# A change to a kernel

A Trainium2 kernel in raw Bass. Each change is traced through the code before it is run; then its result is given, and at the end why.

## The inputs

The reference program's inputs, by name, type and shape:

~~~text
x: float32 [16, 128, 512]
ctx_1024: float32 [16, 128, 256]
fside_BxSx2_0: float32 [16, 128, 2]
L0_xattn_Wq: float32 [512, 512]
L0_xattn_Wkv: float32 [256, 1024]
L0_xattn_Wout: float32 [512, 512]
L0_xattn_bout: float32 [512]
L0_ffn_gate_w: float32 [16, 512]
L0_ffn_bias: float32 [16]
L0_ffn_shared_w1: float32 [352, 512]
L0_ffn_shared_w3: float32 [352, 512]
L0_ffn_shared_w2: float32 [512, 352]
L0_ffn_w1: float32 [16, 352, 512]
L0_ffn_w3: float32 [16, 352, 512]
L0_ffn_w2: float32 [16, 512, 352]
~~~

## The kernel

This version passes the check below. Parts that the changes do not touch are left out, as marked.

~~~python
from contextlib import ExitStack
from math import pi
import concourse.bass as bass
from concourse import mybir
F32 = mybir.dt.float32
F16 = mybir.dt.float16
U32 = mybir.dt.uint32
I32 = mybir.dt.int32
ACT = mybir.ActivationFunctionType
ALU = mybir.AluOpType
AX_X = mybir.AxisListType.X
P = 128
B = 16
DIM, CTX_DIM = 512, 256
KC, KCC = DIM // P, CTX_DIM // P
HEADS, HD = 32, 16
PAIRS = HEADS // 2
STACK = 4 * HD
VW = HD + 1
CH = 4
NCH = HEADS // CH
HALF = HEADS // 2
RING = 4
PLACED = 8
SUB = 2
COUNTED, TABLED = 3, 10
ROT = HD // 2
E, TOPK = 16, 2
INNER = 352
W13 = 2 * INNER
ICH = [(0, P), (P, P), (2 * P, INNER - 2 * P)]
T = B * P
GROUPS = B * TOPK
LEAST = (T * TOPK) // (SUB * P)
TILES = LEAST + E - 1
SUBS = SUB * TILES
SHARED = B // SUB
EPS = 1e-5
SCALE = HD ** -0.5
W_SCALE = 2.0 ** 8
ROUND = float(3 << 22)
class TileSems:
    def __init__(self, sem):
        self.xe_loaded = [sem(f"xe_loaded{n}") for n in range(2)]
        self.xe_gathered = [sem(f"xe_gathered{n}") for n in range(2)]
        self.xeT_done = sem("xeT_done")
# ... lines 47 to 54 left out
        self.y_done = sem("y_done")
        self.y_ready = sem("y_ready")
def build(nc, x, ctxT, pos, wq, wkv, wo, bout, gateT, gbias, s13, s2, e13, e2, out):
    with ExitStack() as stack:
        def sb(name, shape, dt=F32):
            return stack.enter_context(nc.sbuf_tensor(name, shape, dt))
        def ps(name, shape, dt=F32):
            return stack.enter_context(nc.psum_tensor(name, shape, dt))
        def sem(name):
            return stack.enter_context(nc.semaphore(name))
        xn2_dram = nc.dram_tensor("xn2_dram", [T, 2 * DIM], F16, kind="Internal").ap()
        stream = sb("stream", [P, B, DIM])
# ... lines 67 to 78 left out
        before = sb("before", [P, P], F16)
# ... lines 80 to 150 left out
        w13 = sb("w13", [P, 2, KC, W13])
        w2 = sb("w2", [P, 2, len(ICH), DIM])
# ... lines 153 to 159 left out
        def split_in(words):
            at = words.bitcast(F16)
            return (at[:, 0:2 * KC * W13].rearrange("p (a c n) -> p a c n", a=2, c=KC),
                    at[:, 2 * KC * W13:].rearrange("p (a c n) -> p a c n", a=2, c=len(ICH)))
        split = {0: split_in(used_twice[:, 0:each]), 1: split_in(used_twice[:, each:2 * each]),
                 "shared": split_in(used_twice_too[:, 0:each])}
        xe = sb("xe", [P, 2, 2, DIM], F16)
# ... lines 167 to 207 left out
        xn2_stored = sem("xn2_stored"); gate_done = sem("gate_done"); logits_kept = sem("logits_kept")
# ... lines 209 to 212 left out
        w13_loaded = [sem(f"w13_loaded{n}") for n in range(2)]
        w2_loaded = [sem(f"w2_loaded{n}") for n in range(2)]
# ... lines 215 to 217 left out
        sems = TileSems(sem)
        out_stored = sem("out_stored"); y_added = sem("y_added")
        x_t = x.rearrange("b p d -> p b d")
        block = stack.enter_context(nc.Block())
        def later(b, n):
            return not isinstance(b, int) or b >= n
        def pipeline(body, eng, first, last, loop_from, loops, ahead=()):
            def step(b, par):
                def on(d, part, *args):
                    if isinstance(b, int) and b + d == 0 and part in ahead:
                        return
                    if not isinstance(b, int) or 0 <= b + d < B:
                        part(b + d, (par + d) % 2, *args)
                body(b, on)
# ... lines 232 to 238 left out
        def tile_count(eng):
            eng.wait_ge(experts_known, 3)
            return eng.value_load(tiles_in_use[0:1, 0:1], min_val=LEAST, max_val=TILES)
        def pairs(body, eng, ahead=None, halves=False):
            kinds = ["shared"] * SHARED + ["routed"] * TILES + [None] * 2
            parts = [(u,) for u in range(SUB)] if halves else [()]
            def one(*args):
                for part in parts:
                    if ahead:
                        ahead(*args, *part)
                    body(*args, *part)
            def two(r, base):
                for u in range(2):
                    one(r * 2 + (base + u), u, ["routed"] * 3)
            def one_if_used(j, *args):
                for part in parts:
                    if ahead and args[-1][2]:
                        with eng.If(count > j + (1 - SHARED)):
                            ahead(j, *args, *part)
                    body(j, *args, *part)
            def some_if_used(pairs_of):
                first, rest = pairs_of[0], pairs_of[1:]
                with eng.If(count > first[0] - SHARED):
                    one_if_used(*first)
                    if rest:
                        some_if_used(rest)
            for j in range(SHARED + 2):
                one(j, j % 2, kinds[j:j + 3])
            with eng.Fori(0, (LEAST - 4) // 2) as r:
                two(r, SHARED + 2)
            count = tile_count(eng)
            done = SHARED + LEAST - 2
            with eng.Fori(0, (TILES - 1 - LEAST) // 2) as r:
                some_if_used([(r * 2 + (done + u), u, ["routed"] * 3) for u in range(2)])
            some_if_used([(j, j % 2, kinds[j:j + 3]) for j in range(SHARED + TILES - 3, SHARED + TILES)])
            return count
        def split_no(j):
            return j - (SHARED - 2)
        assert SHARED % 2 == 0 and LEAST % 2 == 0 and TILES % 2 == 1
        @block.sync
        def _(sp):
            sp.nop().then_inc(xn2_stored, 16)
            sp.dma_start(stream[:, 0:1, :], x_t[:, 0:1, :]).then_inc(x_early, 16)
            sp.dma_start(wkv_in, wkv.rearrange("(c p) n -> p c n", p=P)).then_inc(w_kv, 16)
# ... lines 283 to 292 left out
            def store_xn2(b, par):
                sp.wait_ge(xn2_lo, b + 1)
                sp.wait_ge(xn2_stored, b * 16 + 16)
                sp.dma_start(xn2_dram[bass.ds(b * P, P)], xn2_parts[:, par].rearrange("p a d -> p (a d)")).then_inc(xn2_stored, 16)
            def load_ctx(b, half):
                if later(b, 2):
                    sp.wait_ge(ctx_lo, b - 1)
                sp.wait_ge(ctx_loaded, b * 16)
                sp.dma_start(ctx_sb[:, half], ctxT[bass.ds(b, 1)].rearrange("o (c p) t -> p (o c) t", p=P)).then_inc(ctx_loaded, 16)
            def step(b, on):
                on(4, load_ctx)
                if isinstance(b, int) and b == B:
                    sp.wait_ge(xn2_stored, 3 * 16)
                    for n in range(2):
                        sp.dma_start(xe[:, n].rearrange("p a d -> p (a d)"), xn2_dram[n * P:(n + 1) * P]).then_inc(sems.xe_loaded[n], 16)
                on(-1, store_xn2)
            load_ctx(2, 0)
            load_ctx(3, 1)
            sp.wait_ge(w_lo, KCC + 2 * KC)
            sp.dma_start(w13[:, 0], s13.rearrange("(c p) n -> p c n", p=P)).then_inc(w_shared, 16)
            sp.dma_start(w2[:, 0, 0:2, :], s2[0:2 * P].rearrange("(c p) n -> p c n", p=P)).then_inc(w_shared, 16)
            sp.dma_start(w2[0:ICH[2][1], 0, 2, :], s2[2 * P:INNER]).then_inc(w_shared, 16)
            pipeline(step, sp, 0, B, 2, (B - 6) // 2)
            sp.wait_ge(xn2_stored, B * 16 + 16)
            def expert_of(j, kept):
                e = sp.value_load(tile_expert_i[0:1, bass.ds(j - SHARED, 1)], min_val=0, max_val=E - 1)
                new = {"cond": sp.value_load(tile_new[0:1, bass.ds(j - SHARED, 1)], min_val=0, max_val=1)} if kept else {}
                return e, new
            def load_weights(j, par):
                e, new = expert_of(j, True)
                done = split_no(j - 2)
                sp.wait_ge(lo13, done * KC)
                sp.dma_start(w13[:, par], e13[bass.ds(e, 1)].rearrange("o (c p) n -> p (o c) n", p=P), **new).then_inc(w13_loaded[par], 16)
                sp.wait_ge(lo2, done * len(ICH))
                sp.dma_start(w2[:, par, 0:2, :], e2[bass.ds(e, 1), 0:2 * P].rearrange("o (c p) n -> p (o c) n", p=P), **new).then_inc(w2_loaded[par], 16)
                sp.dma_start(w2[0:ICH[2][1], par, 2, :], e2[bass.ds(e, 1), 2 * P:INNER].rearrange("o p n -> (o p) n"), **new).then_inc(w2_loaded[par], 16)
            FIRST = SHARED // 2
            def first_weights(n):
                for par in range(2):
                    piece = n - (FIRST + par) * SUB
                    if piece not in range(3):
                        continue
                    if piece == 0:
                        sp.wait_ge(experts_known, 3)
                    e, _ = expert_of(SHARED + par, False)
                    if piece < 2:
                        sp.wait_ge(lo13, KC)
                        c = piece * KC // 2
                        sp.dma_start(w13[:, par, c:c + KC // 2], e13[bass.ds(e, 1), c * P:(c + KC // 2) * P].rearrange("o (c p) n -> p (o c) n", p=P)).then_inc(w13_loaded[par], 16)
                    else:
                        sp.wait_ge(lo2, len(ICH))
                        sp.dma_start(w2[:, par, 0:2, :], e2[bass.ds(e, 1), 0:2 * P].rearrange("o (c p) n -> p (o c) n", p=P)).then_inc(w2_loaded[par], 16)
                        sp.dma_start(w2[0:ICH[2][1], par, 2, :], e2[bass.ds(e, 1), 2 * P:INNER].rearrange("o p n -> (o p) n")).then_inc(w2_loaded[par], 16)
            def load_rows(n, u):
                sp.wait_ge(sems.xeT_done, n - 1)
                sp.dma_start(xe[:, u].rearrange("p a d -> p (a d)"), xn2_dram[n * P:(n + 1) * P]).then_inc(sems.xe_loaded[u], 16)
            def ahead(j, par, kinds):
                if kinds[0] == "routed" and kinds[2]:
                    load_weights(j + 2, par)
            def pair(j, par, kinds):
                if kinds[0] == "shared":
                    for u in range(SUB):
                        n = j * SUB + u
                        if kinds[1] == "shared":
                            load_rows(n + 2, u)
                        first_weights(n)
                        sp.wait_ge(sems.y_ready, n + 1)
                        sp.dma_start(out[n * P:(n + 1) * P], stream[:, n, :]).then_inc(out_stored, 16)
            sp.dma_start(out[T:T + P], stream[:, 0, :]).then_inc(out_stored, 16)
            pairs(pair, sp, ahead=ahead)
            sp.wait_ge(out_stored, (B + 1) * 16)
        @block.tensor
        def _(pe):
            def transpose_rows(rows, done):
                for c in range(KC):
                    mm = pe.transpose(p_tr[:, c, :], rows[:, c * P:(c + 1) * P], ident[:])
                mm.then_inc(done, 1)
            def xn_transpose(b, par):
                pe.wait_ge(ln1_step, b * 4 + 4)
                if later(b, 1):
                    pe.wait_ge(xnT_lo, b)
                if later(b, 3):
                    pe.wait_ge(logits_kept, b - 2)
                transpose_rows(xn, xnT_done)
            PARTS = [(0, 0), (0, 1), (1, 0)]
            def product(to, rows, w, c, last):
                for r_part, w_part in PARTS:
                    mm = pe.matmul(to, rows[:, r_part, c, :], w[:, w_part, c, :],
                                   start=(c == 0 and r_part + w_part == 0), stop=(c == last and r_part == 1))
                return mm
            def project_q(b, par, c):
                if c == 0:
                    pe.wait_ge(xnT_lo, b + 1)
                    if later(b, 1):
                        pe.wait_ge(q_ready, b)
                    else:
                        pe.wait_ge(w_lo, KCC + KC)
                mm = product(p_qk[:, 0:DIM], xnT, wq16, c, KC - 1)
                if c == KC - 1:
                    mm.then_inc(q_done, 1)
            def project_k(b, par, c):
                if c == 0:
                    pe.wait_ge(ctx_lo, b + 1)
                    if later(b, 1):
                        pe.wait_ge(k_ready, b)
                    else:
                        pe.wait_ge(w_lo, KCC)
                mm = product(p_qk[:, DIM:2 * DIM], ctx16[:, par], wkv16[:, :, :, 0:DIM], c, KCC - 1)
                if c == KCC - 1:
                    mm.then_inc(k_done, 1)
            def project_v(b, par, c):
                if c == 0:
                    pe.wait_ge(ctx_lo, b + 1)
                    if later(b, 2):
                        pe.wait_ge(ln2_step, b * 5 - 9)
                    elif later(b, 1):
                        pe.wait_ge(vlo_ready, b)
                mm = product(p_v[:], ctx16[:, par], wkv16[:, :, :, DIM:2 * DIM], c, KCC - 1)
                if c == KCC - 1:
                    mm.then_inc(v_done, 1)
            def stack_transpose(b, par, g):
# ... lines 414 to 419 left out
                elif g == 2:
                    pe.wait_ge(kT_ready[0], b * 2 + 2)
                else:
                    pe.wait_ge(qT_ready, b * 2 + 2)
                for n in range(8):
# ... lines 425 to 443 left out
            def negmax_transpose(b, par):
                pe.wait_ge(max_ready, b * NCH + NCH)
                pe.wait_ge(kT_ready[1], b * 2 + 2)
                pe.transpose(p_st[:, 0, :], negmax[:], ident16[:]).then_inc(negT_done, 1)
            def shifted_scores(b, par, c):
                if c == 0:
                    pe.wait_ge(negT_ready, b + 1)
                if c >= 2:
                    pe.wait_ge(phi_ready, b * NCH + c - 1)
                for n in range(CH):
                    h = CH * c + n
                    to = p_sc[c % 2][:, n * P:(n + 1) * P]
                    pe.matmul(to, kT[:, h // 2, h % 2, :], qT[:, h // 2, :], start=True, stop=False)
                    mm = pe.matmul(to, ident16[:, h:h + 1].broadcast_to([P, P]), negmaxT[:], start=False, stop=True)
                mm.then_inc(shifted, 1)
# ... lines 459 to 474 left out
            def attn_transpose(b, par):
                pe.wait_ge(attn_ready, b * 2 + 2)
                last_xn = B if isinstance(b, int) and b + 3 > B else b + 3
                pe.wait_ge(xnT_lo, last_xn)
                if isinstance(b, int) and b + 3 > B:
                    pe.wait_ge(logits_kept, b)
                transpose_rows(attn, attnT_done)
# ... lines 482 to 493 left out
            def xn2_transpose(b, par):
                pe.wait_ge(ln2_step, b * 5 + 5)
                pe.wait_ge(attnT_lo, b + 1)
                transpose_rows(xn2[:, par], xn2T_done)
            def gate_logits(b, par):
                pe.wait_ge(xn2T_ready, b + 1)
                for c in range(KC):
                    mm = pe.matmul(p_tr[:, 0, 0:E], xn2T[:, c, :], gate_sb[:, c, :], start=(c == 0), stop=(c == KC - 1))
                mm.then_inc(gate_done, 1)
# ... lines 503 to 554 left out
            def rows_transpose(n, u, j, kind):
                if kind == "shared":
                    pe.wait_ge(sems.xe_loaded[u], j * 16 + 16)
                else:
                    pe.wait_ge(sems.xe_gathered[u], (j - (SHARED - 1)) * 16)
                for a in range(2):
                    for c in range(KC):
                        mm = pe.transpose(p_xT[:, a, c, :], xe[:, u, a, c * P:(c + 1) * P], ident16[:])
                mm.then_inc(sems.xeT_done, 1)
            def gate_up(n, u, j, par, kind):
                pe.wait_ge(sems.xeT_ready, n + 1)
                if kind == "routed":
                    pe.wait_ge(lo13, split_no(j) * KC)
                w = split["shared" if kind == "shared" else par][0]
                for p_out, at, done in ((p_g, 0, sems.g_done), (p_u, INNER, sems.u_done)):
                    for c in range(KC):
                        for x_part, w_part in PARTS:
                            mm = pe.matmul(p_out, xeT[:, u, x_part, c, :], w[:, w_part, c, at:at + INNER],
                                           start=(c == 0 and x_part + w_part == 0), stop=(c == KC - 1 and x_part == 1))
                    mm.then_inc(done, 1)
            def hidden_transpose(n):
                pe.wait_ge(sems.hidden_ready, n + 1)
                for c in range(len(ICH)):
                    mm = pe.transpose(p_hT[:, c * P:(c + 1) * P], hidden[:, c * P:(c + 1) * P], ident[:])
                mm.then_inc(sems.hT_done, 1)
            def down(n, u, j, par, kind):
# ... lines 581 to 584 left out
                if kind == "routed":
                    pe.wait_ge(lo2, split_no(j) * len(ICH))
                w = split["shared" if kind == "shared" else par][1]
                for c, (i, k) in enumerate(ICH):
# ... lines 589 to 592 left out
            def count():
                pe.wait_ge(masks_ready, 1)
                pe.matmul(p_st32[:], before[:], mask16[:].rearrange("p g e -> p (g e)"), start=True, stop=False)
                for g in range(GROUPS - 1):
                    rest = GROUPS - 1 - g
                    pe.matmul(p_rank[:, g + 1:GROUPS, :], ones16[:],
                              mask16[:, g:g + 1, :].broadcast_to([P, rest, E]),
                              start=False, stop=(g == GROUPS - 2))
                for g in range(GROUPS):
                    mm = pe.matmul(p_total, ones16[:], mask16[:, g, :], start=(g == 0), stop=(g == GROUPS - 1))
                mm.then_inc(counted, 1)
            def place():
                pe.wait_ge(placed, GROUPS // PLACED + 1)
                for g in range(GROUPS):
                    pe.matmul(p_table, row_is[:, g, :], number_at[:, g].rearrange("p k t -> p (k t)"), start=(g == 0), stop=False)
                    mm = pe.matmul(p_table[:, SUBS:2 * SUBS], row_is[:, g, :], gate_lo_at[:, g, :], start=False, stop=(g == GROUPS - 1))
                mm.then_inc(table_made, 1)
            def pair(j, par, kinds):
                for u in range(SUB):
                    n = j * SUB + u
                    hidden_transpose(n)
                    if u == 0:
                        gate_up(n + 1, 1, j, par, kinds[0])
                    elif kinds[1]:
                        gate_up(n + 1, 0, j + 1, 1 - par, kinds[1])
                    if kinds[1]:
                        rows_transpose(n + 2, u, j + 1, kinds[1])
                    down(n, u, j, par, kinds[0])
                    if kinds[0] == "shared":
                        if n == COUNTED:
                            count()
                        if n == TABLED:
                            place()
# ... lines 626 to 630 left out
            rows_transpose(1, 1, 0, "shared")
            pe.wait_ge(lo13, KC)
            pe.wait_ge(lo2, len(ICH))
            gate_up(0, 0, 0, 0, "shared")
            pairs(pair, pe)
        @block.scalar
        def _(act):
            def xnT_copy(b, par):
                act.wait_ge(xnT_done, b + 1)
                if later(b, 1):
                    act.wait_ge(q_done, b)
                act.copy(xnT[:, 0], p_tr[:]).then_inc(xnT_hi, 1)
            def q_copy(b, par):
                act.wait_ge(q_done, b + 1)
                if later(b, 1):
                    act.wait_ge(rot_step, b * 2 - 1)
                    act.wait_ge(swapped, b * 2)
                act.activation(qk[:, 0:DIM], p_qk[:, 0:DIM], ACT.Copy, scale=1 / W_SCALE).then_inc(q_ready, 1)
            def k_copy(b, par):
                act.wait_ge(k_done, b + 1)
                if later(b, 1):
                    act.wait_ge(rot_step, b * 2 - 1)
                    act.wait_ge(swapped, b * 2)
                act.activation(qk[:, DIM:2 * DIM], p_qk[:, DIM:2 * DIM], ACT.Copy, scale=1 / W_SCALE).then_inc(k_ready, 1)
            def vhi_copy(b, par):
                act.wait_ge(v_done, b + 1)
                if later(b, 2):
                    act.wait_ge(pv_done, b * NCH - NCH)
                act.activation(vhi[:, par, :, 0:HD], p_v[:].rearrange("p (h d) -> p h d", d=HD), ACT.Copy, scale=1 / W_SCALE).then_inc(vhi_ready, 1)
            def hi_copy(b, par):
                act.wait_ge(rot_step, b * 2 + 2)
                if later(b, 1):
                    act.wait_ge(st_done, b * 4)
                act.copy(parts[:, :, 0:HD], rot[:].rearrange("p (h d) -> p h d", d=HD)).then_inc(hi_ready, 1)
            def qT_copy(b, par, half):
                act.wait_ge(st_done, b * 4 + (2 * half + 1))
                if later(b, 1):
                    act.wait_ge(shifted, b * NCH)
                act.copy(qT[:, 8 * half:8 * half + 8, :], p_st[:]).then_inc(qT_ready, 1)
            def kT_copy(b, par):
                act.wait_ge(st_done, b * 4 + 4)
                for a in range(2):
                    rows = slice(a * STACK, (a + 1) * STACK)
                    act.copy(kT[rows, 8:16, a, :], p_st[rows]).then_inc(kT_ready[1], 1)
            def exp(b, par, c):
                act.wait_ge(shifted, b * NCH + c + 1)
                if later(b, 1) or c >= RING:
                    act.wait_ge(plo_ready, b * NCH + c + 1 - RING)
                act.activation(prob[:, c % RING, :], p_sc[c % 2][:], ACT.Exp, scale=SCALE).then_inc(exp_ready, 1)
                if later(b, 1) or c >= RING:
                    act.wait_ge(pv_done, b * NCH + c + 1 - RING)
                act.activation(phi[:, c % RING, :], p_sc[c % 2][:], ACT.Exp, scale=SCALE).then_inc(phi_ready, 1)
            def attnT_copy(b, par):
                act.wait_ge(attnT_done, b + 1)
                if later(b, 1):
                    act.wait_ge(wo_done, b)
                act.copy(attnT[:, 0], p_tr[:]).then_inc(attnT_hi, 1)
            def xn2T_copy(b, par):
                act.wait_ge(xn2T_done, b + 1)
                act.copy(xn2T[:], p_tr[:]).then_inc(xn2T_ready, 1)
            def xn2_high(b, par):
                act.wait_ge(ln2_step, b * 5 + 5)
                if later(b, 1):
                    act.wait_ge(xn2_stored, b * 16)
                act.copy(xn2_parts[:, par, 0], xn2[:, par]).then_inc(xn2_hi, 1)
            def ctx_high(b, par):
                act.wait_ge(ctx_loaded, b * 16 + 16)
                if later(b, 2):
                    act.wait_ge(k_done, b - 1)
                    act.wait_ge(v_done, b - 1)
                act.copy(ctx16[:, par, 0], ctx_sb[:, par]).then_inc(ctx_hi, 1)
            def weights_high(to, rows, chunks, loaded):
                act.wait_ge(loaded, 16)
                for c in range(chunks):
                    act.activation(to[:, 0, c], rows[:, c], ACT.Copy, scale=W_SCALE).then_inc(w_hi, 1)
            def split_shared():
                act.wait_ge(w_shared, 3 * 16)
                act.wait_ge(shifted, B * NCH)
                for c in range(KC):
                    act.activation(split["shared"][0][:, 0, c], w13[:, 0, c], ACT.Copy, scale=W_SCALE).then_inc(hi13, 1)
                for c, (i, k) in enumerate(ICH):
                    act.activation(split["shared"][1][0:k, 0, c], w2[0:k, 0, c], ACT.Copy, scale=W_SCALE).then_inc(hi2, 1)
            def keep_logits(b, par):
                act.wait_ge(gate_done, b + 1)
                act.copy(logits[:, bass.ds(b, 1), :], p_tr[:, 0:1, 0:E]).then_inc(logits_kept, 1)
            weights_high(wkv16, wkv_in, KCC, w_kv)
            ctx_high(0, 0)
# ... lines 718 to 744 left out
                on(1, exp, 0)
                if isinstance(b, int) and b == B - 1:
                    split_shared()
                if isinstance(b, int) and b == -2:
                    weights_high(wo16, wo_in, KC, w_o)
            pipeline(step, act, -3, B, 2, (B - 5) // 2, ahead=[ctx_high, xnT_copy])
            act.wait_ge(logits_kept, B)
            act.activation(score[:], logits[:], ACT.Exp, scale=-1.0).then_inc(gate_exp, 1)
            def xeT_copy(n, u):
                act.wait_ge(sems.xeT_done, n + 1)
                if later(n, 2):
                    act.wait_ge(sems.u_done, n - 1)
                act.copy(xeT[:, u], p_xT).then_inc(sems.xeT_ready, 1)
            def gate_act(n):
                act.wait_ge(sems.g_done, n + 1)
                if later(n, 1):
                    act.wait_ge(sems.hidden_ready, n)
                act.activation(act_g[:], p_g, ACT.Silu, scale=1 / W_SCALE).then_inc(sems.act_ready, 1)
            def hT_high(n):
                act.wait_ge(sems.hT_done, n + 1)
                if later(n, 1):
                    act.wait_ge(sems.y_done, n)
                act.copy(hiddenT[:, 0], p_hT.rearrange("p (c t) -> p c t", t=P)).then_inc(sems.hT_hi, 1)
            def w13_high(j, par, c):
                if c == 0:
                    if isinstance(j, int) and j == SHARED:
                        act.wait_ge(table_made, 1)
                    act.wait_ge(w13_loaded[par], (j - SHARED - par) * 8 + 32)
                    act.wait_ge(sems.u_done, (j - 1) * SUB)
                act.activation(split[par][0][:, 0, c], w13[:, par, c], ACT.Copy, scale=W_SCALE).then_inc(hi13, 1)
            def w2_high(j, par, c):
                if c == 0:
                    act.wait_ge(w2_loaded[par], (j - SHARED - par) * 16 + 32)
                    act.wait_ge(sems.y_done, (j - 1) * SUB)
                k = ICH[c][1]
                act.activation(split[par][1][0:k, 0, c], w2[0:k, par, c], ACT.Copy, scale=W_SCALE).then_inc(hi2, 1)
            xeT_copy(0, 0)
            xeT_copy(1, 1)
            gate_act(0)
            def pair(j, par, kinds):
                n = j * SUB
                split_next = kinds[1] == "routed"
                hT_high(n)
                if split_next:
                    w13_high(j + 1, 1 - par, 0)
                    w13_high(j + 1, 1 - par, 1)
                gate_act(n + 1)
                if split_next:
                    w13_high(j + 1, 1 - par, 2)
                    w13_high(j + 1, 1 - par, 3)
                if kinds[1]:
                    xeT_copy(n + 2, 0)
                hT_high(n + 1)
                if split_next:
                    w2_high(j + 1, 1 - par, 0)
                    w2_high(j + 1, 1 - par, 1)
                if kinds[1]:
                    gate_act(n + 2)
                if split_next:
                    w2_high(j + 1, 1 - par, 2)
                if kinds[1]:
                    xeT_copy(n + 3, 1)
            pairs(pair, act)
        @block.vector
        def _(dve):
            def ln(step, per, at, b, rows, stats, mv, rstd_ready, rstd, to, part):
                base = b * per + at
                if part == "stats":
                    dve.bn_stats(stats[:], rows).then_inc(step, 1)
                    dve.wait_ge(step, base + 1)
                    dve.memset(carrier_dve[:], 0.0)
                    dve.bn_aggr(mv[:], stats[:]).then_inc(step, 1)
                    dve.wait_ge(step, base + 2)
                    dve.tensor_scalar(mv[:, 1:2], mv[:, 1:2], EPS, None, ALU.add).then_inc(step, 1)
                else:
                    dve.wait_ge(rstd_ready, b + 1)
                    dve.tensor_scalar(to, rows, mv[:, 0:1], rstd[:, 0:1], ALU.subtract, ALU.mult).then_inc(step, 1)
            def row(b):
                return stream[:, bass.ds(b, 1), :].rearrange("p o d -> p (o d)")
            def ln1_stats(b, par):
                if not later(b, 2):
                    dve.wait_ge(x_early, b * 16 + 16)
                else:
                    dve.wait_ge(x_late, 16)
                ln(ln1_step, 4, 0, b, row(b), stats1, mv1, rstd1_ready, rstd1, xn[:], "stats")
            def ln1_norm(b, par):
                if later(b, 1):
                    dve.wait_ge(xnT_done, b)
                ln(ln1_step, 4, 0, b, row(b), stats1, mv1, rstd1_ready, rstd1, xn[:], "norm")
            def ln2_stats(b, par):
                dve.wait_ge(ln2_step, b * 5 + 1)
                dve.memset(carrier_dve[:], 0.0)
                ln(ln2_step, 5, 1, b, row(b), stats2, mv2, rstd2_ready, rstd2, xn2[:, par, :], "stats")
            def ln2_norm(b, par):
                if later(b, 2):
                    dve.wait_ge(xn2_lo, b - 1)
                    dve.wait_ge(xn2T_done, b - 1)
                ln(ln2_step, 5, 1, b, row(b), stats2, mv2, rstd2_ready, rstd2, xn2[:, par, :], "norm")
            def xnT_low(b, par):
                dve.wait_ge(xnT_hi, b + 1)
                dve.tensor_tensor(xnT[:, 1], p_tr[:], xnT[:, 0], ALU.subtract).then_inc(xnT_lo, 1)
            def attnT_low(b, par):
                dve.wait_ge(attnT_hi, b + 1)
                dve.tensor_tensor(attnT[:, 1], p_tr[:], attnT[:, 0], ALU.subtract).then_inc(attnT_lo, 1)
            def weights_low(to, rows, chunks, before_them):
                for c in range(chunks):
                    dve.wait_ge(w_hi, before_them + c + 1)
                    dve.scalar_tensor_tensor(to[:, 1, c], rows[:, c], W_SCALE, to[:, 0, c], ALU.mult, ALU.subtract).then_inc(w_lo, 1)
            def residual(b, par):
                dve.wait_ge(wo_done, b + 1)
                dve.wait_ge(bias_added, b + 1)
                dve.scalar_tensor_tensor(row(b), p_v[:], 1 / W_SCALE, row(b), ALU.mult, ALU.add).then_inc(ln2_step, 1)
            def vlo_make(b, par):
                dve.wait_ge(vhi_ready, b + 1)
                dve.scalar_tensor_tensor(vlo[:, par, :, 0:HD], p_v[:].rearrange("p (h d) -> p h d", d=HD), 1 / W_SCALE,
                                         vhi[:, par, :, 0:HD], ALU.mult, ALU.subtract).then_inc(vlo_ready, 1)
            def rotate_cos(b, par):
                dve.wait_ge(q_ready, b + 1)
                dve.wait_ge(k_ready, b + 1)
                if later(b, 1):
                    dve.wait_ge(lo_ready, b)
                c = cos_t[:, bass.ds(b, 1), :].broadcast_to([P, 2 * HEADS, HD])
                dve.tensor_tensor(rot[:].rearrange("p (h d) -> p h d", d=HD), qk[:].rearrange("p (h d) -> p h d", d=HD), c, ALU.mult).then_inc(rot_step, 1)
            def rotate_add(b, par):
                dve.wait_ge(rot_step, b * 2 + 1)
                dve.wait_ge(swapped, b * 2 + 2)
                dve.tensor_tensor(rot[:], rot[:], swp[:], ALU.add).then_inc(rot_step, 1)
            def parts_double(b, par):
                dve.wait_ge(lo_ready, b + 1)
                q, k = parts[:, 0:HEADS], parts[:, HEADS:2 * HEADS]
                dve.tensor_copy(q[:, :, 2 * HD:4 * HD], q[:, :, 0:2 * HD]).then_inc(parts_ready, 1)
                dve.tensor_copy(k[:, :, 2 * HD:3 * HD], k[:, :, HD:2 * HD]).then_inc(parts_ready, 1)
                dve.tensor_copy(k[:, :, 3 * HD:4 * HD], k[:, :, 0:HD]).then_inc(parts_ready, 1)
            def kT_copy(b, par):
                dve.wait_ge(st_done, b * 4 + 2)
                for a in range(2):
                    rows = slice(a * STACK, (a + 1) * STACK)
                    dve.tensor_copy(kT[rows, 0:8, a, :], p_st[rows]).then_inc(kT_ready[0], 1)
            def row_max(b, par, c):
                dve.wait_ge(scored, b * NCH + c + 1)
                if c == 0 and later(b, 1):
                    dve.wait_ge(negT_done, b)
                dve.tensor_reduce(negmax[:, CH * c:CH * c + CH], p_sc[c % 2][:].rearrange("p (h t) -> p h t", t=P),
                                  AX_X, ALU.max, negate=True).then_inc(max_ready, 1)
            def neg_copy(b, par):
                dve.wait_ge(negT_done, b + 1)
                if later(b, 1):
                    dve.wait_ge(shifted, b * NCH)
                dve.tensor_copy(negmaxT[:], p_st[:, 0, :]).then_inc(negT_ready, 1)
# ... lines 894 to 904 left out
            def w2_low(to, par, c):
                k = ICH[c][1]
                dve.scalar_tensor_tensor(to[1][0:k, 1, c], w2[0:k, par, c], W_SCALE, to[1][0:k, 0, c],
                                         ALU.mult, ALU.subtract).then_inc(lo2, 1)
            def w13_low(to, par, c):
                dve.scalar_tensor_tensor(to[0][:, 1, c], w13[:, par, c], W_SCALE, to[0][:, 0, c],
                                         ALU.mult, ALU.subtract).then_inc(lo13, 1)
            def split_shared():
                dve.wait_ge(w_shared, 3 * 16)
                for c in range(KC):
                    dve.wait_ge(hi13, c + 1)
                    w13_low(split["shared"], 0, c)
                for c in range(len(ICH)):
                    dve.wait_ge(hi2, c + 1)
                    w2_low(split["shared"], 0, c)
            dve.wait_ge(x_early, 16)
            ln1_stats(0, 0)
# ... lines 922 to 968 left out
                on(0, neg_copy)
                on(-1, attnT_low)
                if isinstance(b, int) and b == B - 0:
                    split_shared()
                on(1, rotate_cos)
                on(1, rotate_add)
                on(2, ln1_norm)
                on(-1, residual)
                on(3, ln1_stats)
                on(-1, ln2_stats)
                on(1, parts_double)
                on(-1, ln2_norm)
                if isinstance(b, int) and b == -2:
                    weights_low(wo16, wo_in, KC, KCC + KC)
            pipeline(step, dve, -3, B, 3, (B - 6) // 2, ahead=[ln1_stats, ln1_norm, xnT_low])
            def hidden_make(n):
                dve.wait_ge(sems.act_ready, n + 1)
                dve.wait_ge(sems.u_done, n + 1)
                if later(n, 1):
                    dve.wait_ge(sems.hT_done, n)
                dve.tensor_tensor(hidden[:, 0:INNER], p_u, act_g[:], ALU.mult).then_inc(sems.hidden_ready, 1)
            def hT_low(n):
                dve.wait_ge(sems.hT_hi, n + 1)
                dve.tensor_tensor(hiddenT[:, 1], p_hT.rearrange("p (c t) -> p c t", t=P), hiddenT[:, 0], ALU.subtract).then_inc(sems.hT_lo, 1)
            def y_take(n, u, j, par, kind):
                dve.wait_ge(sems.y_done, n + 1)
                if kind == "shared":
                    dve.scalar_tensor_tensor(row(n), p_y[u][:], W_SCALE ** -2, row(n), ALU.mult, ALU.add).then_inc(sems.y_ready, 1)
                else:
                    q = n - B
                    if later(j, SHARED + 2):
                        dve.wait_ge(y_added, (j - (SHARED + 1)) * (SUB * 16))
                    dve.tensor_scalar(ye[:, par, u], p_y[u][:], gate_at[:, bass.ds(q, 1)], None, ALU.mult).then_inc(sems.y_ready, 1)
            hidden_make(0)
            steps = [0]
            def then(ins):
                ins.then_inc(route, 1)
                steps[0] += 1
                dve.wait_ge(route, steps[0])
            def each_e(row_of_e, n):
                return row_of_e.rearrange("p (o e) -> p o e", o=1).broadcast_to([P, n, E])
            def each_sub(t):
                return t[:].rearrange("p (g o) -> p g o", o=1).broadcast_to([P, GROUPS, SUBS])
            def two_best(batches_of):
                for b in batches_of:
                    then(dve.max(best[:, b, :], routing[:, b, :]))
                    then(dve.max_index(best_at[:, b, :], best[:, b, :], routing[:, b, :]))
            def routing_scores():
                dve.wait_ge(gate_exp, 1)
                then(dve.tensor_scalar(score[:], score[:], 1.0, None, ALU.add))
                then(dve.reciprocal(score[:], score[:]))
                then(dve.tensor_tensor(routing[:], score[:], each_e(gbias_sb[:], B), ALU.add))
            def choose():
                then(dve.tensor_copy(chosen[:], best_at[:, :, 0:TOPK]))
                chosen_g = chosen[:].rearrange("p b (k o) -> p (b k) o", o=1)
                then(dve.tensor_tensor(mask[:], each_e(expert_no[:], GROUPS), chosen_g.broadcast_to([P, GROUPS, E]), ALU.is_equal))
                dve.tensor_copy(mask16[:], mask[:]).then_inc(masks_ready, 1)
            def pick():
                s4 = score[:].rearrange("p b (o e) -> p b o e", o=1).broadcast_to([P, B, TOPK, E])
                w4 = work[:].rearrange("p (b k) e -> p b k e", k=TOPK)
                m4 = mask[:].rearrange("p (b k) e -> p b k e", k=TOPK)
                then(dve.tensor_tensor(w4, m4, s4, ALU.mult))
                then(dve.tensor_reduce(picked[:], w4, AX_X, ALU.add))
                then(dve.tensor_reduce(pick_sum[:], picked[:], AX_X, ALU.add))
            def gates_make():
                then(dve.reciprocal(pick_sum[:], pick_sum[:]))
                then(dve.tensor_tensor(gates[:], picked[:], pick_sum[:].rearrange("p (b o) -> p b o", o=1).broadcast_to([P, B, TOPK]),
                                       ALU.mult))
                g = gates[:].rearrange("p b k -> p (b k)")
                then(dve.tensor_scalar(gate_hi[:], g, W_SCALE, None, ALU.mult))
                then(dve.scalar_tensor_tensor(gate_lo[:], g, W_SCALE, gate_hi[:], ALU.mult, ALU.subtract))
            def tiles_make():
                dve.wait_ge(counted, 1)
                rows = SUB * P
                then(dve.tensor_scalar(tiles_of[:], p_total, 1 / rows, (rows - 1) / rows - 0.5 + 0.5 / rows, ALU.mult, ALU.add))
                then(dve.tensor_scalar(tiles_of[:], tiles_of[:], ROUND, -ROUND, ALU.add, ALU.add))
# ... lines 1045 to 1049 left out
                then(dve.tensor_scalar(tile_expert[:], tile_expert[:], float(E - 1), None, ALU.min))
                dve.tensor_copy(tile_expert_i[:], tile_expert[:]).then_inc(experts_known, 1)
                dve.tensor_tensor(tile_new[:, 2:TILES], tile_expert[:, 2:TILES], tile_expert[:, 0:TILES - 2],
                                  ALU.not_equal).then_inc(experts_known, 1)
                dve.tensor_copy(tiles_in_use[:], tiles_end[:, E - 1:E]).then_inc(experts_known, 1)
            def slots_make():
                then(dve.scalar_tensor_tensor(work[:], each_e(first_slot[:], GROUPS), float(SUB * P), p_rank, ALU.mult, ALU.add))
                then(dve.tensor_tensor(work[:], work[:], mask[:], ALU.mult))
                then(dve.tensor_reduce(slot[:], work[:], AX_X, ALU.add))
            def slot_parts():
                then(dve.tensor_scalar(slot_tile[:], slot[:], 1 / P, -0.5 + 0.5 / P, ALU.mult, ALU.add))
                then(dve.tensor_scalar(slot_tile[:], slot_tile[:], ROUND, -ROUND, ALU.add, ALU.add))
                then(dve.scalar_tensor_tensor(slot_row[:], slot_tile[:], float(-P), slot[:], ALU.mult, ALU.add))
            def rows_of(g):
                dve.tensor_tensor(row_is[:, g:g + PLACED], slot_row[:, g:g + PLACED].rearrange("p (g o) -> p g o", o=1).broadcast_to([P, PLACED, P]),
                                  row_no[:].rearrange("p (o t) -> p o t", o=1).broadcast_to([P, PLACED, P]), ALU.is_equal).then_inc(placed, 1)
            def subs_of():
                then(dve.tensor_tensor(in_sub[:], each_sub(slot_tile), tile_no[:].rearrange("p (o t) -> p o t", o=1).broadcast_to([P, GROUPS, SUBS]),
                                       ALU.is_equal))
            def numbers_of():
                then(dve.tensor_tensor(number_at[:, :, 0, :], in_sub[:], each_sub(token_no), ALU.mult))
            def gates_of(part):
                to, of = ((number_at[:, :, 1, :], gate_hi), (gate_lo_at, gate_lo))[part]
                then(dve.tensor_tensor(to, in_sub[:], each_sub(of), ALU.mult))
                if part == 1:
                    dve.nop().then_inc(placed, 1)
            def tables():
                dve.wait_ge(table_made, 1)
                then(dve.tensor_scalar(gate_at[:], p_table[:, SUBS:2 * SUBS], W_SCALE ** -3, None, ALU.mult))
                then(dve.scalar_tensor_tensor(token_at[:], p_table[:, 0:SUBS], 0.0, spare_no[:], ALU.is_equal, ALU.mult))
                then(dve.scalar_tensor_tensor(token_at[:], p_table[:, 0:SUBS], float(T), token_at[:], ALU.add, ALU.add))
                dve.tensor_copy(to_rows[:], token_at[:]).then_inc(table_ready, 1)
                dve.tensor_scalar(from_rows[:], token_at[:], float(T - 1), None, ALU.min).then_inc(table_ready, 1)
# ... lines 1083 to 1094 left out
            def beside(n, part):
                for do, *args in routing_work.get((n, part), ()):
                    do(*args)
            def w13_next(j, par, chunks):
                for c in chunks:
                    dve.wait_ge(hi13, split_no(j) * KC - (KC - 1 - c))
                    w13_low(split[par], par, c)
            def w2_next(j, par, chunks):
                for c in chunks:
                    dve.wait_ge(hi2, split_no(j) * len(ICH) - (len(ICH) - 1 - c))
                    w2_low(split[par], par, c)
            def pair(j, par, kinds):
                for u, split_next, before_hidden, after_hidden in ((0, w13_next, (0, 1), (2, 3)), (1, w2_next, (0, 1), (2,))):
                    n = j * SUB + u
                    hT_low(n)
                    if kinds[1] == "routed":
                        split_next(j + 1, 1 - par, before_hidden)
                    if kinds[0] == "shared":
                        beside(n, 0)
                    if u == 0 or kinds[1]:
                        hidden_make(n + 1)
                    if kinds[1] == "routed":
                        split_next(j + 1, 1 - par, after_hidden)
                    if kinds[0] == "shared":
                        beside(n, 1)
                    y_take(n, u, j, par, kinds[0])
            pairs(pair, dve)
        @block.gpsimd
        def _(pool):
            def rstd(step, need, to, mv, ready):
                pool.wait_ge(step, need)
                pool.tensor_tensor(to[:], mv[:, 1:2], minus_half[:], ALU.pow).then_inc(ready, 1)
            def rstd1_make(b, par):
                rstd(ln1_step, b * 4 + 3, rstd1, mv1, rstd1_ready)
            def rstd2_make(b, par):
                rstd(ln2_step, b * 5 + 4, rstd2, mv2, rstd2_ready)
            def ctx_low(b, par):
                pool.wait_ge(ctx_hi, b + 1)
                pool.tensor_tensor(ctx16[:, par, 1], ctx_sb[:, par], ctx16[:, par, 0], ALU.subtract).then_inc(ctx_lo, 1)
# ... lines 1134 to 1148 left out
            pool.memset(one_e[:], 1.0).then_inc(cleared, 1)
            pool.iota(row_no[:], [[1, P]], base=0, channel_multiplier=0, allow_small_or_imprecise_dtypes=True).then_inc(cleared, 1)
            pool.iota(token_no[:], [[P, B], [0, TOPK]], base=-T, channel_multiplier=1, allow_small_or_imprecise_dtypes=True).then_inc(cleared, 1)
            pool.iota(expert_no[:], [[1, E]], base=0, channel_multiplier=0, allow_small_or_imprecise_dtypes=True).then_inc(cleared, 1)
            pool.iota(tile_no[:], [[1, SUBS]], base=0, channel_multiplier=0, allow_small_or_imprecise_dtypes=True).then_inc(cleared, 1)
            pool.iota(spare_no[:], [[0, SUBS]], base=0, channel_multiplier=1, allow_small_or_imprecise_dtypes=True).then_inc(cleared, 1)
            pool.wait_ge(cleared, 13)
            pool.affine_select(out=before[:], in_=before[:], compare_op=ALU.is_gt, fill=0.0, base=0,
# ... lines 1157 to 1159 left out
            def row(b):
                return stream[:, bass.ds(b, 1), :].rearrange("p o d -> p (o d)")
            def bias_add(b, par):
                pool.wait_ge(ln1_step, b * 4 + 4)
                pool.tensor_tensor(row(b), row(b), bout_sb[:], ALU.add).then_inc(bias_added, 1)
# ... lines 1165 to 1175 left out
            def lo_make(b, par):
                pool.wait_ge(hi_ready, b + 1)
                pool.tensor_tensor(parts[:, :, HD:2 * HD], rot[:].rearrange("p (h d) -> p h d", d=HD), parts[:, :, 0:HD],
                                   ALU.subtract).then_inc(lo_ready, 1)
            def plo_make(b, par, c):
                pool.wait_ge(phi_ready, b * NCH + c + 1)
                if later(b, 1) or c >= RING:
                    pool.wait_ge(pv_done, b * NCH + c + 1 - RING)
                pool.tensor_tensor(plo[:, c % RING, :], prob[:, c % RING, :], phi[:, c % RING, :], ALU.subtract).then_inc(plo_ready, 1)
            pool.wait_ge(tables_ready, 1)
            def xn2_low(b, par):
                pool.wait_ge(xn2_hi, b + 1)
                pool.tensor_tensor(xn2_parts[:, par, 1], xn2[:, par], xn2_parts[:, par, 0], ALU.subtract).then_inc(xn2_lo, 1)
# ... lines 1189 to 1206 left out
            def gather(j, par, u):
                q = (j - SHARED) * SUB + u
                pool.tensor_copy(from_at[:, par, u:u + 1], from_rows[:, bass.ds(q, 1)]).then_inc(from_copied, 1)
                pool.wait_ge(from_copied, q + 1)
                pool.wait_ge(sems.xeT_done, j * SUB + (u - 1))
                pool.tensor_tensor(carrier_pool[:, u:u + 1], minus_half[:], minus_half[:], ALU.mult)
                pool.indirect_dma_start(out=xe[:, u].rearrange("p a d -> p (a d)"), out_offset=None, in_=xn2_dram,
                                        in_offset=bass.IndirectOffsetOnAxis(ap=from_at[:, par, u:u + 1], axis=0)).then_inc(sems.xe_gathered[u], 16)
            def ahead(j, par, kinds, u):
                if kinds[0] == "routed" and kinds[2]:
                    gather(j + 2, par, u)
            def add_rows(j, par, u):
                q = (j - SHARED) * SUB + u
                pool.tensor_copy(to_at[:, par, u:u + 1], to_rows[:, bass.ds(q, 1)]).then_inc(to_copied, 1)
                pool.wait_ge(to_copied, q + 1)
                pool.wait_ge(sems.y_ready, j * SUB + (u + 1))
                if u or later(j, SHARED + 1):
                    pool.wait_ge(y_added, q * 16)
                pool.tensor_tensor(carrier_pool[:, SUB + u:SUB + u + 1], minus_half[:], minus_half[:], ALU.mult)
                pool.indirect_dma_start(out=out, out_offset=bass.IndirectOffsetOnAxis(ap=to_at[:, par, u:u + 1], axis=0),
                                        in_=ye[:, par, u], in_offset=None, compute_op=ALU.add).then_inc(y_added, 16)
            def pair(j, par, kinds, u):
                if kinds[0] == "shared":
                    if j == SHARED - 2:
                        if u == 0:
                            pool.wait_ge(table_ready, 2)
                            pool.wait_ge(xn2_stored, B * 16 + 16)
                        gather(SHARED, 0, u)
                    if j == SHARED - 1:
                        gather(SHARED + 1, 1, u)
                        if u:
                            pool.wait_ge(out_stored, (B + 1) * 16)
                else:
                    add_rows(j, par, u)
            used = pairs(pair, pool, ahead=ahead, halves=True)
            pool.wait_ge(y_added, used * (SUB * 16))
            pool.tensor_tensor(carrier_pool[:, 2 * SUB:2 * SUB + 1], minus_half[:], minus_half[:], ALU.mult)
def kernel(**inputs):
# ... lines 1245 to 1247 left out
    def turned(a):
        return np.ascontiguousarray(np.swapaxes(np.asarray(a), -1, -2))
# ... lines 1250 to 1263 left out
    args = {k: nc.dram_tensor(k, v.shape, mybir.dt.from_np(v.dtype), kind="ExternalInput").ap() for k, v in arrays.items()}
    out = nc.dram_tensor("out", (T + P, DIM), F32, kind="ExternalOutput").ap()
# ... lines 1266 to 1269 left out
~~~

## The check

Each version is built for the chip and then run in the instruction-level simulator with its race detector on. The run must end, and the outputs must be finite and agree with the reference within bounds. A version can fail by a data race, a semaphore race, a deadlock, NaN or inf, wrong values, a read of memory that it has not written, or a refusal by the build. The simulator fills memory that was never written with NaN and refuses most reads of bytes that still belong to an earlier tile. The race detector takes semaphore waits and drains, with what follows from them, as order. Queue order serves between TensorE's matmuls and transposes, except in the row-tile case below; on another engine it does not order a compute instruction's write after an earlier compute instruction's read, whatever the distance. It also counts as data races, when nothing orders them, two engines on one PSUM bank and 32-partition quadrant, reads included; two matmuls from different row tiles of one tiling mode into one bank and quadrant; and two Pool instructions in which different Q7 cores both read or both write the same 16 partitions, the cores being counted from each operand's start partition. A wait on an engine's compute instruction covers its earlier compute instructions. Most reads of SBUF or PSUM bytes last written under another tensor's name are refused, padding included.

## Change 1, to the kernel above

~~~diff
--- before.py
+++ after.py
@@ -318,44 +318,25 @@
                 e = sp.value_load(tile_expert_i[0:1, bass.ds(j - SHARED, 1)], min_val=0, max_val=E - 1)
                 new = {"cond": sp.value_load(tile_new[0:1, bass.ds(j - SHARED, 1)], min_val=0, max_val=1)} if kept else {}
                 return e, new
-            def load_weights(j, par):
-                e, new = expert_of(j, True)
-                done = split_no(j - 2)
+            def load_weights(j, par, kept):
+                e, new = expert_of(j, kept)
+                done = split_no(j - 2) if kept else 1
                 sp.wait_ge(lo13, done * KC)
                 sp.dma_start(w13[:, par], e13[bass.ds(e, 1)].rearrange("o (c p) n -> p (o c) n", p=P), **new).then_inc(w13_loaded[par], 16)
                 sp.wait_ge(lo2, done * len(ICH))
                 sp.dma_start(w2[:, par, 0:2, :], e2[bass.ds(e, 1), 0:2 * P].rearrange("o (c p) n -> p (o c) n", p=P), **new).then_inc(w2_loaded[par], 16)
                 sp.dma_start(w2[0:ICH[2][1], par, 2, :], e2[bass.ds(e, 1), 2 * P:INNER].rearrange("o p n -> (o p) n"), **new).then_inc(w2_loaded[par], 16)
             FIRST = SHARED // 2
-            def first_weights(n):
-                for par in range(2):
-                    piece = n - (FIRST + par) * SUB
-                    if piece not in range(3):
-                        continue
-                    if piece == 0:
-                        sp.wait_ge(experts_known, 3)
-                    e, _ = expert_of(SHARED + par, False)
-                    if piece < 2:
-                        sp.wait_ge(lo13, KC)
-                        c = piece * KC // 2
-                        sp.dma_start(w13[:, par, c:c + KC // 2], e13[bass.ds(e, 1), c * P:(c + KC // 2) * P].rearrange("o (c p) n -> p (o c) n", p=P)).then_inc(w13_loaded[par], 16)
-                    else:
-                        sp.wait_ge(lo2, len(ICH))
-                        sp.dma_start(w2[:, par, 0:2, :], e2[bass.ds(e, 1), 0:2 * P].rearrange("o (c p) n -> p (o c) n", p=P)).then_inc(w2_loaded[par], 16)
-                        sp.dma_start(w2[0:ICH[2][1], par, 2, :], e2[bass.ds(e, 1), 2 * P:INNER].rearrange("o p n -> (o p) n")).then_inc(w2_loaded[par], 16)
-            def load_rows(n, u):
-                sp.wait_ge(sems.xeT_done, n - 1)
-                sp.dma_start(xe[:, u].rearrange("p a d -> p (a d)"), xn2_dram[n * P:(n + 1) * P]).then_inc(sems.xe_loaded[u], 16)
             def ahead(j, par, kinds):
                 if kinds[0] == "routed" and kinds[2]:
-                    load_weights(j + 2, par)
+                    load_weights(j + 2, par, True)
             def pair(j, par, kinds):
                 if kinds[0] == "shared":
+                    if j in (FIRST, FIRST + 1):
+                        sp.wait_ge(experts_known, 3)
+                        load_weights(j - FIRST + SHARED, par, False)
                     for u in range(SUB):
                         n = j * SUB + u
-                        if kinds[1] == "shared":
-                            load_rows(n + 2, u)
-                        first_weights(n)
                         sp.wait_ge(sems.y_ready, n + 1)
                         sp.dma_start(out[n * P:(n + 1) * P], stream[:, n, :]).then_inc(out_stored, 16)
             sp.dma_start(out[T:T + P], stream[:, 0, :]).then_inc(out_stored, 16)
@@ -769,7 +750,7 @@
                 if c == 0:
                     if isinstance(j, int) and j == SHARED:
                         act.wait_ge(table_made, 1)
-                    act.wait_ge(w13_loaded[par], (j - SHARED - par) * 8 + 32)
+                    act.wait_ge(w13_loaded[par], (j - SHARED - par) * 8 + 16)
                     act.wait_ge(sems.u_done, (j - 1) * SUB)
                 act.activation(split[par][0][:, 0, c], w13[:, par, c], ACT.Copy, scale=W_SCALE).then_inc(hi13, 1)
             def w2_high(j, par, c):
@@ -778,8 +759,14 @@
                     act.wait_ge(sems.y_done, (j - 1) * SUB)
                 k = ICH[c][1]
                 act.activation(split[par][1][0:k, 0, c], w2[0:k, par, c], ACT.Copy, scale=W_SCALE).then_inc(hi2, 1)
+            def load_rows(n, u):
+                act.wait_ge(sems.xeT_done, n - 1)
+                act.dma_start(xe[:, u].rearrange("p a d -> p (a d)"), xn2_dram[n * P:(n + 1) * P]).then_inc(sems.xe_loaded[u], 16)
+            act.wait_ge(xn2_stored, B * 16 + 16)
             xeT_copy(0, 0)
+            load_rows(2, 0)
             xeT_copy(1, 1)
+            load_rows(3, 1)
             gate_act(0)
             def pair(j, par, kinds):
                 n = j * SUB
@@ -794,6 +781,8 @@
                     w13_high(j + 1, 1 - par, 3)
                 if kinds[1]:
                     xeT_copy(n + 2, 0)
+                    if kinds[2] == "shared":
+                        load_rows(n + 4, 0)
                 hT_high(n + 1)
                 if split_next:
                     w2_high(j + 1, 1 - par, 0)
@@ -804,6 +793,8 @@
                     w2_high(j + 1, 1 - par, 2)
                 if kinds[1]:
                     xeT_copy(n + 3, 1)
+                    if kinds[2] == "shared":
+                        load_rows(n + 5, 1)
             pairs(pair, act)
         @block.vector
         def _(dve):
@@ -993,6 +984,8 @@
             def y_take(n, u, j, par, kind):
                 dve.wait_ge(sems.y_done, n + 1)
                 if kind == "shared":
+                    if not later(n, 1):
+                        dve.wait_ge(out_stored, 16)
                     dve.scalar_tensor_tensor(row(n), p_y[u][:], W_SCALE ** -2, row(n), ALU.mult, ALU.add).then_inc(sems.y_ready, 1)
                 else:
                     q = n - B
~~~

### Trace

1. The diff in order, with no judgement.
   - SP `load_weights` takes `kept`. With `kept` false, `done` is 1 and no `cond` is passed. It touches `w13`, `w2`, `w13_loaded`, `w2_loaded`.
   - SP loses `first_weights` and `load_rows`. `pair` calls `load_weights(j - FIRST + SHARED, par, False)` for j in (FIRST, FIRST + 1).
   - ACT `w13_high` waits `(j - SHARED - par) * 8 + 16` instead of `+ 32`.
   - ACT gains `load_rows`, a wait on `xn2_stored`, two calls before `pairs` and two in `pair`. They touch `xe`, `xn2_dram`, `xeT_done`, `xe_loaded`.
   - DVE `y_take` waits `out_stored` at 16 for n = 0.

2. First weights, indices. SHARED = 16 // 2 = 8 and FIRST = 4. At j = 4, par = 0, the call is `load_weights(8, 0, False)`; at j = 5, par = 1, it is `load_weights(9, 1, False)`. Tile 8 belongs in slot 0 and tile 9 in slot 1, as `ahead` continues with tile 10 in slot 0. `expert_of` reads column j - SHARED, so 0 and 1, after `experts_known` at 3. Before, piece 0 fell at n = 8 and n = 10, the first halves of the same j, so SP meets that wait at the same place and before the same output store. No new cycle arises there.

3. Are the old contents of `w13` and `w2` still being read? Slot 0 holds the shared weights. `sp.wait_ge(lo13, done * KC)` is 4 and `lo2` is 3. In `split_shared`, DVE increments `lo13` after waiting `hi13`, so both ACT's and DVE's reads are behind that value. The removed code used the same two thresholds. The next load, tile 10, has done = split_no(8) = 2, so `lo13` at 8 and `lo2` at 6, which means tile 8 has been split. Closed.

4. Counts on `w13_loaded`. The old first load made two DMAs per slot, 32 in all; now one DMA makes 16. The new wait gives 16 for tiles 8 and 9, 32 for tiles 10 and 11 ((2) * 8 + 16), and 16 + 11 * 16 = 192 for tile 30 (22 * 8 + 16 = 192), the twelfth load of slot 0. Each matches. `w2_loaded` still gets two DMAs per tile: 32 for tile 8, 64 for tile 10, against 2 * 16 + 32 = 64. Could tile 10's increments help meet tile 8's wait? No: tile 10's load waits for `lo13` at 8, which follows ACT's wait through `hi13`.

5. ACT `load_rows`, indices. Before `pairs` come n = 2 and 3. In `pair`, j = 0 has `kinds[2]` for tile 2, shared, and loads 4 and 5. At j = 3 it loads 10 and 11. At j = 5 `kinds[2]` is tile 7 and it loads 14 and 15. At j = 6 `kinds[2]` is routed and nothing is loaded. With 0 and 1 from SP, all 16 blocks are loaded once. In the dynamic loops `kinds` is all "routed", so no load is emitted there.

6. Does a load overwrite rows PE still reads? `load_rows(n, u)` waits `xeT_done` at n - 1, which is the transposes of block n - 2, the previous holder of `xe[:, u]`. For n = 2 it is 1; for n = 15 it is 14. The preceding `xeT_copy` has already waited for that same count (`xeT_copy(n + 2)` needs n + 3, and `load_rows(n + 4)` needs n + 3), so ACT is not blocked anew. The later `gather(8, 0, 0)` waits 8 * 2 - 1 = 15, behind block 14's transposes, which waited for the ACT load. Writes into the slot are ordered.

7. `xe_loaded` is now raised by SP first and ACT afterwards. Could a PE wait be met by the wrong increments? `rows_transpose` waits j * 16 + 16: 16 for block 0, 32 for block 2, 128 for block 14. ACT's load of block 2 starts only after `xeT_done` is 1, hence after PE's wait at 16; block 4 starts after `xeT_done` is 3, hence after the wait at 32. One DMA per semaphore is in flight, so a wait cannot pass on a mixture. Slot 1 goes alike with 2 and 4. The call transposing block 0 is among left-out lines.

8. Is `xn2_dram` written before ACT reads it? The SP nop gives 16, and 16 chained stores give 16 each, 272 in all. `act.wait_ge(xn2_stored, B * 16 + 16)` is 272. Could this block for ever? Store 15 is issued by SP at step b = 16 and needs `xn2_lo`, from Pool, which needs `xn2_hi` from ACT's pipeline. The new wait stands after that pipeline. SP at b = 16 waits only 48 before loading `xe`, and nothing printed makes it wait for ACT's tile phase. No cycle shows.

9. Does an ACT load arrive too late for PE? ACT issues 2 and 3 before `gate_act(0)`; PE needs 2 in pair 0. ACT issues 4 after `xeT_copy(2, 0)` in pair 0; PE needs it in pair 1. ACT's waits in between (`hT_high(0)`, `gate_act(1)`) come from PE instructions that precede `rows_transpose(2)`. The Trainium skill's DMA page allows plain copies issued from ACT, so the operand is legal.

10. What ordering went with the removed SP loads? `sp.dma_start(out[T:T + P], stream[:, 0, :])` reads stream row 0, and `y_take(0)` overwrites it. Formerly the next SP DMA was `load_rows(2, 0)`, whose `xe_loaded` wait on PE preceded `down(0)`. That link is gone: is the read now open? The new `dve.wait_ge(out_stored, 16)` sits directly before the write. `later(0, 1)` is false, so it is emitted for n = 0.

11. Can another increment meet that 16? The next `out_stored` DMA waits `y_ready` at 1, made by `y_take(0)` after the wait. Only the spare store contributes, and the Trainium skill's DMA page says full 16 means all data landed. SP issues that store before `pairs`, after `xn2_stored` at 272, with no dependence on `y_take`. Other shared rows have one store each, issued after their own `y_ready`, and are not rewritten. Pool still waits `out_stored` at 272.

12. Weighing. Thresholds, slot indices and orders agree, and the one lost ordering is replaced. The riskiest new access is DVE's write of row 0 beside the spare store, closed by `dve.wait_ge(out_stored, 16)`; next is ACT's DMA into `xe`, closed by `act.wait_ge(sems.xeT_done, n - 1)`. What remains is the use of one semaphore by two DMA issuers, ordered as in step 7. The forecast is a pass.

Verdict before the run: it passes the check (chance of passing: 85 in 100).

### Result

The version passed the check. It also gave the right result on a Trainium2 chip.

## Why change 1 passed

A near version failed with a data race:

~~~text
RaceCondition: Single-core race (core 0)
WRITE(stream) without proper synchronization with prior op READ(stream) that updates out_stored to 16, but this WRITE only waited on out_stored >= 0. The prior op is SDMA packets on HWDGE queue of SP (qSPDynamicHW) engines 0,1,2,3,4,5,6,7,8,9,10,11,12,13,14,15 (#45 on engine 0).
Prior Instruction I-168 :  SP DMACopy wait:S[xn2_stored]>=272 out=[dt.float32@out_set+1048576:[[512, 128], [1, 512]]] in=[dt.float32@stream_set:[[8192, 128], [1, 512]]] queue=qSPDynamicHW mode=Copy oob_is_err=True cce_op=AluOpType.bypass single_packet=False ant_dge_precooked=True  update:S[out_stored]+=16
[cut]
~~~

From that version to this one:

~~~diff
--- before.py
+++ after.py
@@ -985,4 +985,6 @@
                 dve.wait_ge(sems.y_done, n + 1)
                 if kind == "shared":
+                    if not later(n, 1):
+                        dve.wait_ge(out_stored, 16)
                     dve.scalar_tensor_tensor(row(n), p_y[u][:], W_SCALE ** -2, row(n), ALU.mult, ALU.add).then_inc(sems.y_ready, 1)
                 else:
~~~

The place most easily broken is stream row 0. SP's `sp.dma_start(out[T:T + P], stream[:, 0, :])` reads it, and `y_take(0)` then overwrites it on DVE.

In the kernel before the change, `load_rows(2, 0)` followed that store on SP's queue. PE's wait on `xe_loaded[0]` in `rows_transpose` for block 2 stands before `down(0)`, and `y_take(0)` waits `y_done`. The Trainium skill's DMA page says an increment lands only after every earlier write from that SDMA engine. Both transfers span 128 partitions, so both use 16 engines. The chain therefore covered the store.

The change moves the load to ACT's queue, and that chain is gone. `dve.wait_ge(out_stored, 16)`, emitted for n = 0 only, replaces it. No other increment can supply the 16: the next `out_stored` DMA waits `y_ready` at 1, which `y_take(0)` makes. The wait cannot block for ever, since SP issues the spare store without needing `y_take`.

The near version lacks only this wait. Its message names I-168, with `out_set+1048576` (T * DIM = 2048 * 512), as the read, and a write that waited on `out_stored >= 0`. The message does not name that write; it is likely `y_take(0)`. The deciding rule, from the DMA page and the message, is that, with the chain through `xe_loaded` gone and no later DMA on SP's queue waited for before `y_take(0)`, it takes a wait on the store's own full completion count to order the read before the write.

The trace in hindsight. Steps 10 and 11 decided it: they found the order lost with SP's loads and closed it with the new wait.

Step 9 is false where it says ACT's waits "come from PE instructions that precede `rows_transpose(2)`". `gate_act(1)` also waits `hidden_ready` at 1, which DVE's `hidden_make(0)` raises. The step's conclusion stands, because `hidden_transpose(0)` waits for the same value before that transpose.

The counts in steps 3 to 8 recompute correctly. Step 7 leaned on a left-out line for block 0, and step 8 on the printed lines of a partly omitted pipeline. The pass settles both for the simulator, and the correct chip run agrees.

To carry over. When DMAs move from one issuing engine's queue to another, check which earlier DMA on the old queue was covered only through their completion, and look for a wait on that DMA's own semaphore before its source is overwritten.
